# A change to a kernel

A Trainium2 kernel in Tile for eight cores. Each change is traced through the code before it is run; then its result is given, and at the end why.

## The kernel

This version passes the check below.

~~~python
import concourse.bass as bass
from concourse import mybir
DT = mybir.dt
BF = DT.bfloat16
F32 = DT.float32
A = mybir.ActivationFunctionType
ALU = mybir.AluOpType
X = mybir.AxisListType.X
C8 = ("core_a", "core_b", "hbm")
G = [list(range(8))]
SAFE = 1.0
def input_shard_spec():
    return {
        "ctx_4096": (None, C8, None),
        "L0_xattn_Wq": (None, C8),
        "L0_attn_dt_bias": (C8,),
        "L0_attn_D": (C8,),
        "L0_attn_norm_w": (C8,),
        "L0_attn_out_proj_w": (None, C8),
        "L0_ffn_W_e": (None, None, C8),
        "L0_ffn_b_e": (None, C8),
    }
def kernel(tc, ins, outs):
    with tc.sbuf_pool(name="sb", bufs=1) as sb, tc.psum_pool(name="ps", bufs=1) as ps:
        with tc.manual_schedule():
            body(tc, ins, outs, sb, ps)
def body(tc, ins, outs, sb, ps):
    nc = tc.nc
    V, S, P, T = nc.vector, nc.scalar, nc.gpsimd, nc.tensor
    out = outs[0]
    def after(inst, on, why):
        tc.add_manual_dep(
            inst.ins,
            on.ins.name,
            mybir.DependencyInfo(mybir.DependencyClass.Sync, mybir.DependencyReason.DATA),
            reason=why,
        )
    def tile(name, shape, dtype=BF):
        return sb.tile(shape, dtype, name=name)
    def bank(b, name, shape, dtype=F32):
        return ps.tile(list(shape), dtype, name=name, offset=b * 2048)
    tcount = [0]
    def pt_(name, shape=(128, 1024), dtype=BF):
        tcount[0] += 1
        return bank(4 + tcount[0] % 2, name, shape, dtype)
    ctx = tile("ctx", [128, 2, 512])
    wk = tile("wk", [128, 4, 128])
    wv = tile("wv", [128, 4, 128])
    xs = tile("x", [128, 512])
    wq = tile("wq", [128, 4, 64])
    wo = tile("wo", [128, 4, 512])
    ctx_rows = ins["ctx_4096"][0].rearrange("(a p) d -> p a d", p=128)
    nc.sync.dma_start(out=ctx[:, 0, :], in_=ctx_rows[:, 0, :])
    nc.scalar.dma_start(out=ctx[:, 1, :], in_=ctx_rows[:, 1, :])
    nc.sync.dma_start(out=xs[:], in_=ins["x"][0])
    S.preload_act_table_set("natural_log_exp_and_others")
    nc.scalar.dma_start(out=wk[:], in_=ins["L0_xattn_Wk"].rearrange("(p a) d -> p a d", a=4))
    nc.scalar.dma_start(out=wv[:], in_=ins["L0_xattn_Wv"].rearrange("(p a) d -> p a d", a=4))
    nc.scalar.dma_start(out=wq[:], in_=ins["L0_xattn_Wq"].rearrange("(p a) d -> p a d", a=4))
    pid = nc.sync.partition_id()
    inw = ins["L0_attn_in_proj_w"]
    winx = tile("winx", [128, 8, 512])
    wing = tile("wing", [128, 8, 512])
    winbc = tile("winbc", [128, 2, 512])
    wdt = tile("wdt", [128, 512])
    cwr = tile("cwr", [10, 512])
    cbr = tile("cbr", [128, 1280])
    smr = tile("smr", [128, 32])
    nwr = tile("nwr", [128, 128])
    wop = tile("wop", [128, 4, 1024])
    we = tile("we", [128, 8, 4, 64])
    wg = tile("wg", [128, 4, 8])
    ber = tile("ber", [1, 512])
    bgr = tile("bgr", [1, 8])
    x_rows = inw[8192:16384].rearrange("(g i p) d -> g p i d", g=8, i=8)
    g_rows = inw[0:8192].rearrange("(g i p) d -> g p i d", g=8, i=8)
    bc_rows = inw[16384:18432].rearrange("(b g p) d -> g p b d", b=2, g=8)
    dt_rows = inw[18432:18560].rearrange("(g h) d -> g h d", g=8)
    cw_ = ins["L0_attn_conv_w"]
    cb_ = ins["L0_attn_conv_b"]
    opw = ins["L0_attn_out_proj_w"].rearrange("(b p) c -> p b c", p=128)
    def load(dst, src):
        return nc.sync.dma_start(out=dst, in_=src)
    def load_rows(dst, rows, i0, n):
        return load(dst[:, i0 : i0 + n, :], rows[bass.ds(pid, 1), :, i0 : i0 + n, :][0])
    load_rows(winx, x_rows, 0, 4)
    load(cwr[0:8, :], cw_[0:8192].rearrange("(g i p) o k -> g i (p o k)", g=8, i=8)[bass.ds(pid, 1)][0])
    load(cwr[8:10, :], cw_[8192:10240].rearrange("(b g p) o k -> g b (p o k)", b=2, g=8)[bass.ds(pid, 1)][0])
    load_rows(winx, x_rows, 4, 4)
    junk = tile("junk", [128, 512])
    ident = tile("ident", [128, 128])
    identf = tile("identf", [128, 128], F32)
    tri = tile("tri", [128, 128])
    strict = tile("strict", [128, 128])
    onesf = tile("onesf", [128, 128], F32)
    ones = tile("ones", [128, 128])
    epsc = tile("epsc", [128, 1], F32)
    sel = tile("sel", [128, 16])
    diagD = tile("diagD", [128, 16, 128])
    vsnd = tile("vsnd", [128, 2, 8, 18])
    ksnd = tile("ksnd", [128, 258])
    blk = tile("blk", [128, 16])
    nblk = tile("nblk", [128, 4, 16])
    part = tile("part", [128, 514])
    hid = tile("hid", [128, 128], F32)
    negA = tile("negA", [128, 16], F32)
    xpre = tile("xpre", [128, 10, 131])
    kall = tile("kall", [128, 258])
    q_e = tile("q_e", [128, 512])
    q_o = tile("q_o", [128, 512])
    q16 = q_e[0:16, :].rearrange("p (r q) -> p r q", r=4)
    blk8 = tile("blk8", [128, 8], F32)
    me = tile("me", [128, 1], F32)
    mo = tile("mo", [128, 1], F32)
    V.memset(ones[:], 1.0)
    V.memset(junk[:], 0.0)
    V.memset(onesf[:], 1.0)
    V.memset(epsc[:], 1e-5)
    V.memset(vsnd[:, :, :, 16:18], 1.0)
    V.memset(ksnd[:, 257:258], 0.0)
    P.affine_select(ident[:], ones[:], [[-1, 128]], ALU.is_equal, 0.0, base=0, channel_multiplier=1)
    P.affine_select(tri[:], ones[:], [[1, 128]], ALU.is_ge, 0.0, base=0, channel_multiplier=-1)
    P.affine_select(strict[:], ones[:], [[-1, 128]], ALU.is_gt, 0.0, base=0, channel_multiplier=1)
    P.affine_select(identf[:], onesf[:], [[-1, 128]], ALU.is_equal, 0.0, base=0, channel_multiplier=1)
    P.iota(hid[:], [[-1, 128]], base=-1, channel_multiplier=0, allow_small_or_imprecise_dtypes=True)
    pidp = nc.gpsimd.partition_id()
    pidv = nc.vector.partition_id()
    P.tensor_copy(negA[:], hid[:, bass.ds(pidp * 16, 16)])
    P.tensor_copy(sel[:], ident[:, bass.ds(pidp * 16, 16)])
    P.memset(xpre[:, :, 0:3], 0.0)
    P.memset(cbr[:], 0.0)
    P.memset(smr[:], 0.0)
    P.memset(nwr[:], 0.0)
    P.memset(wdt[:], 0.0)
    V.tensor_reduce(blk[:], ident[:].rearrange("p (r i) -> p i r", i=16), axis=X, op=ALU.max)
    V.tensor_reduce(blk8[:], ident[:].rearrange("p (r i) -> p r i", i=16), axis=X, op=ALU.max)
    V.tensor_reduce(me[:], blk8[:, 0::2], axis=X, op=ALU.max)
    V.tensor_reduce(mo[:], blk8[:, 1::2], axis=X, op=ALU.max)
    P.tensor_scalar(
        nblk[:], blk[:].unsqueeze(1).to_broadcast([128, 4, 16]), -1.0 / 512, 0.0, op0=ALU.mult, op1=ALU.add
    )
    P.memset(part[:, 512:514], 0.0)
    def warm(n):
        jp = bank(7, "jp", [128, 128])
        for _ in range(n):
            T.matmul(jp[:], junk[:, 0:128], junk[:, 0:128], start=True, stop=True)
    warm(16)
    ctxT = tile("ctxT", [128, 4, 256])
    cps = [pt_("ctp"), pt_("ctp")]
    for r in range(2):
        for a in range(4):
            T.transpose(
                cps[a // 2][:, (a % 2) * 256 + r * 128 : (a % 2) * 256 + r * 128 + 128], ctx[:, r, a::4], ident[:]
            )
    st0 = tile("st0", [128, 6], F32)
    mv0 = tile("mv0", [128, 2], F32)
    rs0 = tile("rs0", [128, 1], F32)
    xcb = tile("xcb", [128, 512])
    V.bn_stats(st0[:], xs[:])
    S.copy(ctxT[:, 0:2, :].rearrange("p a k -> p (a k)"), cps[0][:, 0:512])
    V.tensor_copy(ctxT[:, 2:4, :].rearrange("p a k -> p (a k)"), cps[1][:, 0:512])
    warm(5)
    V.bn_aggr(mv0[:], st0[:])
    S.activation(rs0[:], mv0[:, 1:2], A.Ln, bias=epsc[:])
    S.activation(rs0[:], rs0[:], A.Exp, scale=-0.5)
    V.tensor_scalar(xcb[:], xs[:], mv0[:, 0:1], None, op0=ALU.subtract)
    kp = bank(0, "kp", [128, 256])[:]
    vp = bank(2, "vp", [128, 256])[:]
    for a in range(4):
        T.matmul(kp, wk[:, a, :], ctxT[:, a, :], start=a == 0, stop=a == 3)
    xp_ = pt_("xnp")
    for a in range(4):
        T.transpose(xp_[:, a * 128 : a * 128 + 128], xcb[:, a::4], ident[:])
    for r in range(2):
        for a in range(4):
            T.matmul(
                vp[:, r * 128 : r * 128 + 128],
                ctxT[:, a, r * 128 : r * 128 + 128],
                wv[:, a, :],
                start=a == 0,
                stop=a == 3,
            )
    V.tensor_reduce(ksnd[:, 256:257], kp, axis=X, op=ALU.max, apply_absolute_value=True)
    xcT = tile("xcT", [128, 4, 128])
    S.copy(xcT[:].rearrange("p a k -> p (a k)"), xp_[:, 0:512])
    S.copy(ksnd[:, 0:256], kp)
    gate_in = V.tensor_copy(vsnd[:, :, :, 0:16], vp.rearrange("p (r s d) -> p r s d", r=2, s=8))
    v16 = tile("v16", [128, 8, 2, 18])
    with tc.collective(replica_groups=G, shared_outs=[kall[:], v16[:]], sems=2) as cc:
        cc.remote_dma_broadcast_einops(kall[:], ksnd[:], remote_sem=cc.sems[0], rearrange="R (S p) f -> S (R p) f")
        cc.remote_dma_broadcast_einops(v16[:], vsnd[:], remote_sem=cc.sems[1], rearrange="R p a S d -> S p R a d")
        kv_trig = cc.last_trigger
        cc.wait_inc(cc.sems[0], 16, acquire=[kall[:]])
        cc.wait_inc(cc.sems[1], 16, acquire=[v16[:]])
    after(load_rows(winbc, bc_rows, 0, 2), gate_in, "behind the k/v exchange")
    load_rows(wing, g_rows, 0, 4)
    load(smr[0:1, 0:16], ins["L0_attn_dt_bias"][:].unsqueeze(0))
    load(smr[0:1, 16:32], ins["L0_attn_D"][:].unsqueeze(0))
    load(nwr[0:8, :], ins["L0_attn_norm_w"].rearrange("(i p) -> i p", p=128))
    load(wdt[0:16, :], dt_rows[bass.ds(pid, 1)][0])
    load_rows(wing, g_rows, 4, 4)
    load(wo[:], ins["L0_xattn_Wo"].rearrange("(a p) d -> p a d", p=128))
    load(cbr[0:1, 0:1024], cb_[0:8192].rearrange("(g c) -> g c", g=8)[bass.ds(pid, 1)])
    load(
        cbr[0:1, 1024:1280].rearrange("o (b c) -> o b c", b=2),
        cb_[8192:10240].rearrange("(b g c) -> g b c", b=2, g=8)[bass.ds(pid, 1)],
    )
    load(wop[:, :, 0:512], opw[:, :, 0:512])
    load(wop[:, :, 512:1024], opw[:, :, 512:1024])
    wxT = tile("wxT", [128, 8, 4, 128])
    wgT = tile("wgT", [128, 8, 4, 128])
    wbcT = tile("wbcT", [128, 2, 4, 128])
    wdtT = tile("wdtT", [128, 4, 16])
    woT = tile("woT", [128, 8, 514])
    wsum = tile("wsum", [128, 8], F32)
    woc = tile("woc", [128, 4, 512])
    nw = tile("nw", [128, 8], F32)
    smb = tile("smb", [128, 32], F32)
    diagw = tile("diagw", [128, 10, 4, 128])
    wjk = tile("wjk", [128, 512])
    wjv = tile("wjv", [128, 512])
    pcount = [0]
    def piece(name, shape=(128, 1024), dtype=BF):
        pcount[0] += 1
        return bank(6 + pcount[0] % 2, name, shape, dtype)
    def tr_rows(src, dst, i0, evac=True):
        tp = piece("wtp")
        for i in range(2):
            for a in range(4):
                o = (i * 4 + a) * 128
                T.transpose(tp[:, o : o + 128], src[:, i0 + i, a * 128 : a * 128 + 128], ident[:])
        if evac:
            V.tensor_copy(dst[:, i0 : i0 + 2].rearrange("p i a c -> p (i a c)"), tp[:])
        return tp
    def tr_small():
        tdt = bank(1, "tdt", (128, 104), F32)
        for a in range(4):
            T.matmul(tdt[:, a * 16 : a * 16 + 16], wdt[:, a * 128 : a * 128 + 128], ident[:, 0:16], start=True, stop=True)
        T.matmul(tdt[:, 64:72], nwr[:], ident[:, 0:8], start=True, stop=True)
        T.matmul(tdt[:, 72:104], ones[:], smr[:], start=True, stop=True)
        V.tensor_copy(wdtT[:].rearrange("p a h -> p (a h)"), tdt[:, 0:64])
        V.tensor_copy(nw[:], tdt[:, 64:72])
        V.tensor_copy(smb[:], tdt[:, 72:104])
    def wop_evac(c, tp, eng):
        if eng == "V":
            V.tensor_scalar(
                woT[:, c, 0:512], tp, nw[:, c : c + 1], 0.0, op0=ALU.mult, op1=ALU.add, accum_out=wsum[:, c : c + 1]
            )
        else:
            S.activation(woT[:, c, 0:512], tp, A.Copy, scale=nw[:, c : c + 1], accum_out=wsum[:, c : c + 1])
    def tr_wop(ci0, eng, bk, later=False, first=8):
        tp = bank(bk, "otp", (128, 2, 512), BF)
        def tr(n0, n1):
            for n in range(n0, n1):
                i, b = n // 4, n % 4
                T.transpose(
                    tp[:, i, b * 128 : b * 128 + 128],
                    wop[:, b, (ci0 + i) * 128 : (ci0 + i) * 128 + 128],
                    ident[:],
                )
        tr(0, first)
        def evac(i):
            wop_evac(ci0 + i, tp[:, i, :], eng[i])
        if first < 8:
            return evac, lambda: tr(first, 8)
        if later:
            return evac
        evac(0)
        evac(1)
    def diag(i):
        P.tensor_tensor(
            diagw[:, i],
            ident[:].unsqueeze(1).to_broadcast([128, 4, 128]),
            cw[:, :, i : i + 1].to_broadcast([128, 4, 128]),
            op=ALU.mult,
        )
    def wo_mean(a):
        V.tensor_scalar(
            wjv[:], wo[:, a, :], -1.0 / 512, 0.0, op0=ALU.mult, op1=ALU.add, accum_out=wom[:, a : a + 1]
        )
    def woc_(eng, a):
        eng.tensor_scalar(woc[:, a, :], wo[:, a, :], 1.0, wom[:, a : a + 1], op0=ALU.mult, op1=ALU.add)
    qp = [bank(1 + 2 * h, "qp", [128, 32]) for h in range(2)]
    for h in range(2):
        for a in range(4):
            T.matmul(qp[h][:], xcT[:, a, :], wq[:, a, h * 32 : h * 32 + 32], start=a == 0, stop=a == 3)
    qrep = tile("qrep", [128, 4, 8, 16])
    rs4 = tile("rs4", [128, 1], F32)
    cw = tile("cw", [128, 4, 10], F32)
    V.tensor_scalar(rs4[:], rs0[:], 0.25, None, op0=ALU.mult)
    def q_in(h):
        return qp[h][:].rearrange("p (r d) -> p r d", r=2).unsqueeze(2).to_broadcast([128, 2, 8, 16])
    V.tensor_scalar(qrep[:, 0:2], q_in(0), rs4[:, 0:1], None, op0=ALU.mult)
    S.activation(qrep[:, 2:4], q_in(1), A.Copy, scale=rs4[:, 0:1])
    wth = [bank((4, 6)[i], "wth", [128, 512], BF) for i in range(2)]
    for i in range(2):
        for a in range(4):
            T.transpose(wth[i][:, a * 128 : a * 128 + 128], winx[:, i, a * 128 : a * 128 + 128], ident[:])
    qt0 = [bank(h, "qt0", [128, 256], BF) for h in range(2)]
    def q_tr(dst, r):
        T.transpose(dst, qrep[:, r].rearrange("p s d -> p (s d)"), ident[:])
    for r in range(4):
        q_tr(qt0[r // 2][:, r % 2 * 128 : r % 2 * 128 + 128], r)
    qt1 = bank(6, "qt1", [128, 512], BF)
    for r in range(4):
        q_tr(qt1[:, r * 128 : r * 128 + 128], r)
    cwp = bank(5, "cwp", [128, 4, 10], BF)
    for j in range(4):
        T.transpose(cwp[:, j, :], cwr[:, j::4], ident[0:10, 0:10])
    wt2 = piece("wtp")
    def tr_2(i):
        for a in range(4):
            o = (i * 4 + a) * 128
            T.transpose(wt2[:, o : o + 128], winx[:, 2 + i, a * 128 : a * 128 + 128], ident[:])
    tr_2(0)
    mq = tile("mq", [128, 1], F32)
    mk = tile("mk", [128, 8], F32)
    bmax = tile("bmax", [128, 1], F32)
    flag = tile("flag", [1, 1], DT.int32)
    wom = tile("wom", [128, 4], F32)
    V.tensor_copy(wxT[:, 1].rearrange("p a c -> p (a c)"), wth[1][:])
    V.tensor_tensor(mk[:], blk8[:], kall[:, 256:257].to_broadcast([128, 8]), op=ALU.mult)
    S.activation(q_e[:, 0:256], qt0[0][:], A.Copy, scale=me[:, 0:1])
    V.tensor_scalar(q_e[:, 256:512], qt0[1][:], me[:, 0:1], None, op0=ALU.mult)
    S.copy(wxT[:, 0].rearrange("p a c -> p (a c)"), wth[0][:])
    V.tensor_copy(cw[:], cwp[:])
    for i in (8, 9, 0, 1, 2, 3):
        diag(i)
    groups = ((0, 0), (1, 0), (1, 1), (0, 1))
    sps = []
    def group(n):
        u, a = groups[n]
        q = q_e if u == 0 else q_o
        for e in (2 * n, 2 * n + 1):
            sps.append(bank(((e + 1) % 3) * 2, "sp", [128, 2, 512]))
        for i in range(4):
            rows = slice(32 * i, 32 * i + 32)
            T.matmul(
                sps[2 * n + i // 2][:, i % 2, :],
                kall[rows, a * 128 : a * 128 + 128],
                q[rows, :],
                start=True,
                stop=True,
            )
    def expo(sp, scale):
        pt = sb.tile([128, 2, 512], BF, name="pt", tag="pt", bufs=8)
        S.activation(
            pt[:].rearrange("p a q -> p (a q)"), sp[:].rearrange("p a q -> p (a q)"), A.Exp, scale=scale
        )
        return pt
    def pv(n, pt, blocks):
        for x in range(2):
            for r in range(4):
                T.matmul(
                    o_ps[:, r, :],
                    pt[:, x, r * 128 : r * 128 + 128],
                    v16[:, blocks[x][0], blocks[x][1], 0:17],
                    start=(n == 0 and x == 0 and r == 0),
                    stop=(n == 7 and x == 1),
                    skip_group_check=True,
                )
    group(0)
    tr_2(1)
    V.tensor_reduce(mq[:], qt1[:], axis=X, op=ALU.max, apply_absolute_value=True)
    V.tensor_scalar(q_o[:], qt1[:], mo[:, 0:1], None, op0=ALU.mult)
    bp = bank(1, "bp", [128, 8])
    def pv_(e):
        u, a = groups[e // 2]
        pv(e, pts[e], [(4 * (e % 2) + 2 * x + u, a) for x in range(2)])
    pts = []
    def ex(e):
        pts.append(expo(sps[e], 1.0))
    ex(0)
    T.matmul(bp[:], mq[:].to_broadcast([128, 128]), mk[:], start=True, stop=True)
    V.tensor_reduce(bmax[:], bp[:], axis=X, op=ALU.max)
    V.tensor_copy(wxT[:, 2:4].rearrange("p i a c -> p (i a c)"), wt2[:])
    tr_rows(winx, wxT, 4)
    V.tensor_scalar(flag[:], bmax[0:1, :], SAFE, None, op0=ALU.is_gt)
    group(1)
    ex(1)
    tr_rows(winx, wxT, 6)
    tr_rows(winbc, wbcT, 0)
    ex(2)
    group(2)
    tr_rows(wing, wgT, 0)
    ex(3)
    rv = nc.values_load(flag[0:1, 0:1], min_val=0, max_val=1)
    tr_rows(wing, wgT, 2)
    ex(4)
    group(3)
    tr_rows(wing, wgT, 4)
    ex(5)
    wo_mean(0)
    wo_mean(1)
    tr_rows(wing, wgT, 6)
    o_ps = bank(0, "o_ps", [128, 4, 17])
    tr_small()
    diag(4)
    woc_(P, 0)
    woc_(P, 1)
    ex(6)
    for e in range(6):
        pv_(e)
    ex(7)
    pv_(6)
    pv_(7)
    with tc.If(rv > 0):
        k17 = tile("k17", [17, 8, 256])
        q17 = tile("q17", [17, 512])
        nm = tile("nm", [128, 4, 17])
        mx = tile("mx", [128, 2], F32)
        V.memset(k17[:], 1.0)
        for hf in range(2):
            kf = bank(2 + hf * 2, "kf", [16, 4, 256])
            for i in range(4):
                R = hf * 4 + i
                T.matmul(kf[:, i, :], ident[:, R * 16 : R * 16 + 16], kall[:, 0:256], start=True, stop=True)
            V.tensor_copy(k17[0:16, hf * 4 : hf * 4 + 4, :], kf[:])
        V.memset(q17[:], 0.0)
        V.tensor_copy(q17[0:16, :], q_e[0:16, :])
        V.memset(nm[:], 0.0)
        for r in range(4):
            for hf in range(2):
                sp = bank(2 + hf * 2, "sp", [128, 2, 512])
                for i in range(2):
                    jj = hf * 4 + i * 2
                    T.matmul(
                        sp[:, i, :].rearrange("p (a k) -> p a k", a=2),
                        q16[:, r, :],
                        k17[0:16, jj : jj + 2, :],
                        start=True,
                        stop=True,
                    )
                V.tensor_reduce(mx[:, hf : hf + 1], sp[:].rearrange("p a q -> p (a q)"), axis=X, op=ALU.max)
            V.tensor_scalar(nm[:, r, 16:17], mx[:, 0:1], mx[:, 1:2], -1.0, op0=ALU.max, op1=ALU.mult)
            qm = bank(1, "qm", [17, 128])[:]
            T.matmul(qm, nm[:, r, :], ident[:], start=True, stop=True)
            V.tensor_tensor(
                q17[:, r * 128 : r * 128 + 128], q17[:, r * 128 : r * 128 + 128], qm, op=ALU.add
            )
        oT = bank(1, "oT", [17, 512])
        for j in range(8):
            sp = bank(2 + (j % 2) * 2, "sp", [128, 2, 512])
            for a in range(2):
                T.matmul(sp[:, a, :], k17[:, j, a * 128 : a * 128 + 128], q17[:], start=True, stop=True)
            pt = expo(sp, 1.0)
            for a in range(2):
                T.matmul(oT[:], v16[:, j, a, 0:17], pt[:, a, :], start=j + a == 0, stop=j + a == 8)
        oTs = tile("oTs", [17, 512], F32)
        V.tensor_copy(oTs[:], oT[:])
        for r in range(4):
            T.matmul(
                o_ps[:, r, :], oTs[:, r * 128 : r * 128 + 128], identf[0:17, 0:17], start=True, stop=True,
                skip_group_check=True,
            )
    attn_snd = tile("attn_snd", [128, 64])
    rl = tile("rl", [128, 4], F32)
    V.reciprocal(rl[:], o_ps[:, :, 16])
    V.tensor_tensor(
        attn_snd[:].rearrange("p (r d) -> p r d", r=4),
        o_ps[:, :, 0:16],
        rl[:].unsqueeze(2).to_broadcast([128, 4, 16]),
        op=ALU.mult,
    )
    attnG = tile("attnG", [128, 8, 64])
    with tc.collective(replica_groups=G, shared_outs=[attnG[:]], sems=1) as cc:
        cc.remote_dma_broadcast_einops(attnG[:], attn_snd[:], remote_sem=cc.sems[0], repeat="R p f -> S p R f")
        ag_trig = cc.last_trigger
        cc.wait_inc(cc.sems[0], 16, acquire=[attnG[:]])
    after(
        load(we[:], ins["L0_ffn_W_e"].rearrange("e (a p) c -> p e a c", a=4)), ag_trig, "behind the attention gather"
    )
    load(wg[:], ins["L0_ffn_W_gate"].rearrange("(a p) e -> p a e", a=4))
    load(ber[:].rearrange("o (e c) -> o e c", e=8), ins["L0_ffn_b_e"][:].unsqueeze(0))
    load(bgr[:], ins["L0_ffn_b_gate"][:].unsqueeze(0))
    for i in (5, 6, 7):
        diag(i)
    def diag_D(q4):
        P.tensor_tensor(
            diagD[:, q4 * 4 : q4 * 4 + 4, :],
            ident[:].unsqueeze(1).to_broadcast([128, 4, 128]),
            smb[:, 16 + q4 * 4 : 20 + q4 * 4].unsqueeze(2).to_broadcast([128, 4, 128]),
            op=ALU.mult,
        )
    diag_D(0)
    x1cp = [bank(4 + hf, "x1cp", [128, 2, 128]) for hf in range(2)]
    for c in range(4):
        T.matmul(
            x1cp[c // 2][:, c % 2, :],
            xcb[:, c * 128 : c * 128 + 128],
            ident[:],
            start=c % 2 == 0,
            stop=False,
            skip_group_check=True,
        )
    for a in (2, 3):
        S.activation(wjk[:], wo[:, a, :], A.Copy, scale=-1.0 / 512, accum_out=wom[:, a : a + 1])
    evac_0 = tr_wop(0, "VV", 7, True)
    woc_(V, 2)
    woc_(V, 3)
    evac_0(0)
    evac_0(1)
    evac_2 = tr_wop(2, "VV", 6, True)
    attnT = tile("attnT", [128, 4, 128])
    aflat = attnG[:].rearrange("p r d -> p (r d)")
    for h in range(2):
        atp = bank(2 + h, "atp", [128, 2, 128], BF)
        for i in range(2):
            a = h * 2 + i
            T.transpose(atp[:, i, :], aflat[:, a * 128 : a * 128 + 128], ident[:])
        if h == 0:
            S.copy(attnT[:, 0:2, :], atp[:])
        else:
            V.tensor_copy(attnT[:, 2:4, :], atp[:])
    evac_4 = tr_wop(4, "SV", 1, True)
    evac_2(0)
    evac_2(1)
    evac_4(0)
    x1cT = tile("x1cT", [128, 4, 128])
    sqx = tile("sqx", [128, 4, 128])
    for dch in range(4):
        for a in range(4):
            T.matmul(
                x1cp[dch // 2][:, dch % 2, :],
                woc[:, a, dch * 128 : dch * 128 + 128],
                attnT[:, a, :],
                start=False,
                stop=a == 3,
                skip_group_check=True,
            )
    V.tensor_copy(x1cT[:, 0:2, :], x1cp[0][:])
    S.copy(x1cT[:, 2:4, :], x1cp[1][:])
    V.tensor_tensor(sqx[:, 0:2, :], x1cT[:, 0:2, :], x1cT[:, 0:2, :], op=ALU.mult)
    S.activation(sqx[:, 2:4, :], x1cp[1][:], A.Square)
    evac_4(1)
    tr_wop(6, "VV", 0)
    attO = tile("attO", [128, 4, 16])
    V.tensor_copy(attO[:], attnT[:, :, bass.ds(pidv * 16, 16)])
    x1cs = tile("x1cs", [128, 4, 16])
    V.tensor_copy(x1cs[:], x1cT[:, :, bass.ds(pidv * 16, 16)])
    V.tensor_copy(woT[:, :, 512], wsum[:])
    vB = bank(6, "vB", [128, 129])
    bcp = bank(2, "bcp", [128, 272])
    xpp = [bank(3 + hf, "xpp", [128, 4, 128]) for hf in range(2)]
    def wcol(w, i, c):
        return w[:, i, c, :]
    def x_pe(i0, i1):
        for i in range(i0, i1):
            for a in range(4):
                T.matmul(xpp[i // 4][:, i % 4, :], wcol(wxT, i, a), x1cT[:, a, :], start=a == 0, stop=a == 3)
    def bc_pe(i):
        for a in range(4):
            T.matmul(bcp[:, i * 128 : i * 128 + 128], wcol(wbcT, i, a), x1cT[:, a, :], start=a == 0, stop=a == 3)
    bc_pe(0)
    for a in range(4):
        T.matmul(vB[:, 128:129], sqx[:, a, :], ones[:, 0:1], start=a == 0, stop=a == 3)
    for a in range(4):
        T.matmul(vB[:, 0:128], ones[:], sqx[:, a, :], start=a == 0, stop=a == 3)
    for a in range(4):
        T.matmul(bcp[:, 256:272], x1cT[:, a, :], wdtT[:, a, :], start=a == 0, stop=a == 3)
    bc_pe(1)
    lnv = tile("lnv", [128, 129], F32)
    rB = tile("rB", [128, 129], F32)
    S.activation(lnv[:], vB[:], A.Ln, scale=1.0 / 512, bias=epsc[:])
    S.activation(rB[:], lnv[:], A.Exp, scale=-0.5)
    rBc = rB[:, 0:128]
    x_pe(0, 6)
    z = tile("z", [128, 16], F32)
    zm = tile("zm", [128, 16], F32)
    ez = tile("ez", [128, 16], F32)
    lz = tile("lz", [128, 16], F32)
    dtl = tile("dtl", [128, 16], F32)
    dtt = tile("dtt", [128, 16], F32)
    dA = tile("dA", [128, 16], F32)
    hT = tile("hT", [128, 4, 128])
    P.tensor_tensor(hT[:], x1cT[:], rBc.unsqueeze(1).to_broadcast([128, 4, 128]), op=ALU.mult)
    V.scalar_tensor_tensor(z[:], bcp[:, 256:272], rB[:, 128:129], smb[:, 0:16], op0=ALU.mult, op1=ALU.add)
    V.tensor_scalar(zm[:], z[:], 80.0, None, op0=ALU.min)
    S.activation(ez[:], zm[:], A.Exp)
    S.activation(lz[:], ez[:], A.Ln, bias=1.0)
    S.preload_act_table_set("exp_and_others")
    def xpre_evac(dst, src, n):
        V.tensor_tensor(
            xpre[:, dst : dst + n, 3:131],
            src,
            rBc.unsqueeze(1).to_broadcast([128, n, 128]),
            op=ALU.mult,
        )
    xpre_evac(8, bcp[:, 0:256].rearrange("p (i t) -> p i t", i=2), 2)
    bcu = bank(1, "bcu", [128, 2, 128])
    for i in range(2):
        T.matmul(bcu[:, i, :], cbr[:, 1024 + i * 128 : 1152 + i * 128], ones[:], start=True, stop=False)
        for j in range(4):
            T.matmul(bcu[:, i, :], diagw[:, 8 + i, j, :], xpre[:, 8 + i, j : j + 128], start=False, stop=j == 3)
    for i in range(6, 8):
        for a in range(4):
            T.matmul(xpp[1][:, i - 4, :], wcol(wxT, i, a), hT[:, a, :], start=a == 0, stop=a == 3)
    V.scalar_tensor_tensor(dtl[:], z[:], 0.001, lz[:], op0=ALU.max, op1=ALU.max)
    V.scalar_tensor_tensor(dA[:], dtl[:], 100.0, negA[:], op0=ALU.min, op1=ALU.mult)
    drhs = tile("drhs", [128, 16, 128])
    for q4 in (2, 3):
        P.tensor_tensor(
            drhs[:, q4 * 4 : q4 * 4 + 4, :],
            tri[:].unsqueeze(1).to_broadcast([128, 4, 128]),
            dA[:, q4 * 4 : q4 * 4 + 4].unsqueeze(2).to_broadcast([128, 4, 128]),
            op=ALU.mult,
        )
    for q4 in (1, 2, 3):
        diag_D(q4)
    def drhs_v(h0, h1):
        for h in range(h0, h1):
            V.tensor_scalar(drhs[:, h, :], tri[:], dA[:, h : h + 1], None, op0=ALU.mult)
    bcs = tile("bcs", [128, 2, 128])
    bct = tile("bct", [128, 2, 128])
    gm = tile("gm", [128, 128])
    S.activation(bct[:], bcu[:], A.Tanh, scale=0.5)
    drhs_v(0, 4)
    V.scalar_tensor_tensor(bcs[:], bct[:], 1.0, bcu[:], op0=ALU.add, op1=ALU.mult)
    drhs_v(4, 8)
    S.copy(xpre[:, 6:8, 3:131], xpp[1][:, 2:4, :])
    xpre_evac(0, xpp[0][:], 4)
    xpre_evac(4, xpp[1][:, 0:2, :], 2)
    V.tensor_scalar(dtt[:], dtl[:], 100.0, None, op0=ALU.min)
    Lm = tile("Lm", [128, 16, 128])
    def seg(q4):
        sg = bank((5, 5, 6, 6)[q4], "sg", [128, 512])
        T.matmul(
            sg[:],
            strict[:],
            drhs[:, q4 * 4 : q4 * 4 + 4, :].rearrange("p h l -> p (h l)"),
            start=True,
            stop=True,
        )
        S.activation(Lm[:, q4 * 4 : q4 * 4 + 4, :].rearrange("p h l -> p (h l)"), sg[:], A.Exp)
    xt = tile("xt", [128, 1024])
    xdt = tile("xdt", [128, 1024])
    up = [bank(3 + hf, "up", [128, 512]) for hf in range(2)]
    def conv_pe(c):
        u = up[c // 4][:, c % 4 * 128 : c % 4 * 128 + 128]
        T.matmul(u, ones[:], cbr[:, c * 128 : c * 128 + 128], start=True, stop=False)
        for j in range(4):
            T.matmul(u, xpre[:, c, j : j + 128], diagw[:, c, j, :], start=False, stop=j == 3)
    def conv_silu(hf):
        S.activation(xt[:, hf * 512 : hf * 512 + 512], up[hf][:], A.Silu)
    def times_dt(eng, h0, n):
        def heads(t):
            return t[:, h0 * 64 : (h0 + n) * 64].rearrange("p (h c) -> p h c", h=n)
        eng.tensor_tensor(
            heads(xdt), heads(xt), dtt[:, h0 : h0 + n].unsqueeze(2).to_broadcast([128, n, 64]), op=ALU.mult
        )
    gtp = [bank(hf, "gtp", [128, 4, 128]) for hf in range(2)]
    sg2 = tile("sg2", [128, 8, 128])
    def gate_pe(i0, i1):
        for i in range(i0, i1):
            for a in range(4):
                T.matmul(gtp[i // 4][:, i % 4, :], wcol(wgT, i, a), hT[:, a, :], start=a == 0, stop=a == 3)
    def gate_silu(hf):
        S.activation(sg2[:, hf * 4 : hf * 4 + 4, :], gtp[hf][:], A.Silu)
    def mask(q4):
        V.tensor_tensor(
            Lm[:, q4 * 4 : q4 * 4 + 4, :],
            Lm[:, q4 * 4 : q4 * 4 + 4, :],
            gm[:].unsqueeze(1).to_broadcast([128, 4, 128]),
            op=ALU.mult,
        )
    seg(0)
    gate_pe(0, 2)
    seg(2)
    gate_pe(2, 4)
    seg(1)
    gp = bank(2, "gp", [128, 128])
    T.matmul(gp[:], bcs[:, 0, :], bcs[:, 1, :], start=True, stop=True)
    V.scalar_tensor_tensor(gm[:], gp[:], 0.25, tri[:], op0=ALU.mult, op1=ALU.mult)
    seg(3)
    S.preload_act_table_set("silu_and_others")
    for q4 in (0, 2, 1, 3):
        mask(q4)
    for c in range(4):
        conv_pe(c)
    conv_silu(0)
    for c in range(4, 8):
        conv_pe(c)
    conv_silu(1)
    gate_pe(4, 8)
    gate_silu(0)
    gate_silu(1)
    S.preload_act_table_set("natural_log_exp_and_others")
    times_dt(V, 0, 4)
    times_dt(P, 4, 4)
    times_dt(P, 12, 4)
    times_dt(V, 8, 4)
    x2p = bank(2, "x2p", [16, 512])
    yg = tile("yg", [128, 8, 128])
    sq = tile("sq", [128, 8, 128])
    yp = [bank(3 + hf, "yp", [128, 4, 128]) for hf in range(2)]
    def y_pe(hf):
        for i in range(4):
            ci = hf * 4 + i
            for e in range(2):
                h = ci * 2 + e
                o = yp[hf][e * 64 : e * 64 + 64, i, :]
                T.matmul(o, xt[:, h * 64 : h * 64 + 64], diagD[:, h, :], start=True, stop=False, skip_group_check=True)
                T.matmul(o, xdt[:, h * 64 : h * 64 + 64], Lm[:, h, :], start=False, stop=True, skip_group_check=True)
    def y_out(hf):
        for c0 in (0, 2):
            sl = slice(hf * 4 + c0, hf * 4 + c0 + 2)
            V.tensor_tensor(yg[:, sl, :], yp[hf][:, c0 : c0 + 2, :], sg2[:, sl, :], op=ALU.mult)
        if hf == 0:
            S.activation(sq[:, 0:4, :], yg[:, 0:4, :], A.Square)
        else:
            S.activation(sq[:, 4:6, :], yg[:, 4:6, :], A.Square)
            V.tensor_tensor(sq[:, 6:8, :], yg[:, 6:8, :], yg[:, 6:8, :], op=ALU.mult)
    y_pe(0)
    y_out(0)
    y_pe(1)
    y_out(1)
    ssp = bank(1, "ssp", [128, 1])
    op_ = [bank((5, 0)[i], "op", [128, 256 + i]) for i in range(2)]
    for ci in range(8):
        if ci == 6:
            for c in range(8):
                T.matmul(ssp[:], sq[:, c, :], ones[:, 0:1], start=c == 0, stop=c == 7)
        for i in range(2):
            T.matmul(
                op_[i][:], yg[:, ci, :], woT[:, ci, i * 256 : i * 257 + 256], start=ci == 0, stop=ci == 7
            )
    x2c = bank(6, "x2c", [128, 4, 16])
    T.matmul(x2c[:], ident[:], x1cs[:], start=True, stop=False, skip_group_check=True)
    T.matmul(x2p[:], sel[:], xs[:], start=True, stop=False)
    for a in range(4):
        T.matmul(x2p[:], attO[:, a, :], wo[:, a, :], start=False, stop=False)
    warm(4)
    rg = tile("rg", [128, 1], F32)
    S.activation(rg[:], ssp[:], A.Ln, scale=1.0 / 1024, bias=epsc[:])
    S.activation(rg[:], rg[:], A.Exp, scale=-0.5)
    V.tensor_scalar(part[:, 0:256], op_[0][:], rg[:, 0:1], None, op0=ALU.mult)
    S.activation(part[:, 256:513], op_[1][:], A.Copy, scale=rg[:, 0:1])
    rs_in = tile("rs_in", [128, 514])
    with tc.collective(replica_groups=G, shared_outs=[rs_in[:]], sems=1) as cc:
        cc.remote_dma_broadcast_einops(rs_in[:], part[:], remote_sem=cc.sems[0], rearrange="R (S p) f -> S (R p) f")
        cc.wait_inc(cc.sems[0], 16, acquire=[rs_in[:]])
    T.matmul(
        x2c[:], rs_in[:, 512:513].to_broadcast([128, 128]), nblk[:], start=False, stop=False, skip_group_check=True
    )
    for a in range(4):
        T.matmul(
            x2c[:, a, :], rs_in[:, a * 128 : a * 128 + 128], blk[:], start=False, stop=True, skip_group_check=True
        )
    T.matmul(x2p[:], blk[:], rs_in[:, 0:512], start=False, stop=True)
    sq2 = tile("sq2", [128, 64])
    ln2 = tile("ln2", [128, 16], F32)
    rs2 = tile("rs2", [128, 16], F32)
    vps = bank(4, "vps", [128, 16])
    S.activation(sq2[:], x2c[:].rearrange("p a t -> p (a t)"), A.Square)
    for a in range(4):
        T.matmul(vps[:], ones[:], sq2[:, a * 16 : a * 16 + 16], start=a == 0, stop=a == 3)
    S.activation(ln2[:], vps[:], A.Ln, scale=1.0 / 512, bias=epsc[:])
    S.activation(rs2[:], ln2[:], A.Exp, scale=-0.5)
    x2b = tile("x2b", [16, 512])
    h2s = tile("h2s", [128, 64])
    V.tensor_copy(x2b[:], x2p[:])
    V.tensor_tensor(
        h2s[:].rearrange("p (t a) -> p a t", a=4),
        x2c[:],
        rs2[:].unsqueeze(1).to_broadcast([128, 4, 16]),
        op=ALU.mult,
    )
    h2G = tile("h2G", [128, 8, 64])
    x2G = tile("x2G", [128, 512])
    with tc.collective(replica_groups=G, shared_outs=[h2G[:], x2G[:]], sems=2) as cc:
        cc.remote_dma_broadcast_einops(h2G[:], h2s[:], remote_sem=cc.sems[0], repeat="R p f -> S p R f")
        cc.remote_dma_broadcast_einops(x2G[:], x2b[:], remote_sem=cc.sems[1], repeat="R p f -> S (R p) f")
        cc.wait_inc(cc.sems[0], 16, acquire=[h2G[:]])
        cc.wait_inc(cc.sems[1], 16, acquire=[x2G[:]])
    h2f = h2G[:].rearrange("p r f -> p (r f)")
    lgp = bank(1, "lgp", [128, 8])
    T.matmul(lgp[:], ones[0:1, :], bgr[:], start=True, stop=False)
    eg = ((0, 4), (4, 6), (6, 8))
    ep = [bank((0, 3, 4)[i], "ep", [128, e1 - e0, 64]) for i, (e0, e1) in enumerate(eg)]
    for i, (e0, e1) in enumerate(eg):
        T.matmul(ep[i][:], ones[0:1, :], ber[:, e0 * 64 : e1 * 64], start=True, stop=False)
    warm(20)
    for a in range(4):
        T.matmul(lgp[:], h2f[:, a::4], wg[:, a, :], start=False, stop=a == 3)
    for i in (0, 2, 1):
        e0, e1 = eg[i]
        for a in range(4):
            T.matmul(ep[i][:], h2f[:, a::4], we[:, e0:e1, a, :], start=False, stop=a == 3)
    m8 = tile("m8", [128, 8], F32)
    wsel = tile("wsel", [128, 8], F32)
    V.max(m8[:], lgp[:])
    V.tensor_scalar(wsel[:], lgp[:], m8[:, 1:2], 0.5, op0=ALU.is_ge, op1=ALU.mult)
    ye = tile("ye", [128, 8, 64])
    yo = bank(5, "yo", [128, 64])
    for e in (6, 7):
        S.activation(ye[:, e, :], ep[2][:, e - 6, :], A.Relu, scale=wsel[:, e : e + 1])
    for i in range(2):
        e0, e1 = eg[i]
        V.scalar_tensor_tensor(
            ye[:, e0:e1, :],
            ep[i][:],
            0.0,
            wsel[:, e0:e1].unsqueeze(2).to_broadcast([128, e1 - e0, 64]),
            op0=ALU.max,
            op1=ALU.mult,
        )
    for e in (0, 1, 2, 3, 6, 7, 4, 5):
        T.matmul(yo[:], ident[:], ye[:, e, :], start=e == 0, stop=e == 5)
    osnd = tile("osnd", [128, 64])
    V.tensor_tensor(osnd[:], yo[:], x2G[:, bass.ds(pidv * 64, 64)], op=ALU.add)
    og = tile("og", [128, 8, 64])
    with tc.collective(replica_groups=G, shared_outs=[og[:]], sems=1) as cc:
        cc.remote_dma_broadcast_einops(og[:], osnd[:], remote_sem=cc.sems[0], repeat="R p f -> S p R f")
        cc.wait_inc(cc.sems[0], 16, acquire=[og[:]])
    nc.sync.dma_start(out=out[0], in_=og[:].rearrange("p r c -> p (r c)"))
~~~

## The check

Each version is built for the chip and then run in the instruction-level simulator with its race detector on. The run must end, and the outputs must be finite and agree with the reference within bounds. A version can fail by a data race, a semaphore race, a deadlock, NaN or inf, wrong values, a read of memory that it has not written, or a refusal by the build. The simulator fills memory that was never written with NaN and refuses most reads of bytes that still belong to an earlier tile. Tile gives a tile its slot at its first write; tiles of one tag take their slots in the order in which the code first writes them, while other ready work may be reordered; a deadlock over slots is found when the kernel is built.

## Change 1, to the kernel above

~~~diff
--- before.py
+++ after.py
@@ -8,7 +8,7 @@
 X = mybir.AxisListType.X
 C8 = ("core_a", "core_b", "hbm")
 G = [list(range(8))]
-SAFE = 1.0
+SAFE = 75.0
 def input_shard_spec():
     return {
         "ctx_4096": (None, C8, None),
@@ -109,7 +109,7 @@
     q_e = tile("q_e", [128, 512])
     q_o = tile("q_o", [128, 512])
     q16 = q_e[0:16, :].rearrange("p (r q) -> p r q", r=4)
-    blk8 = tile("blk8", [128, 8], F32)
+    blk8 = tile("blk8", [128, 8])
     me = tile("me", [128, 1], F32)
     mo = tile("mo", [128, 1], F32)
     V.memset(ones[:], 1.0)
@@ -301,9 +301,16 @@
         T.transpose(dst, qrep[:, r].rearrange("p s d -> p (s d)"), ident[:])
     for r in range(4):
         q_tr(qt0[r // 2][:, r % 2 * 128 : r % 2 * 128 + 128], r)
-    qt1 = bank(6, "qt1", [128, 512], BF)
-    for r in range(4):
-        q_tr(qt1[:, r * 128 : r * 128 + 128], r)
+    qsq = tile("qsq", [128, 4, 16], F32)
+    qn = tile("qn", [128, 4], F32)
+    qm_ = tile("qm", [128, 1], F32)
+    mk = tile("mk", [128, 8])
+    V.tensor_tensor(qsq[:], qrep[:, :, 0, :], qrep[:, :, 0, :], op=ALU.mult)
+    V.tensor_reduce(qn[:], qsq[:], axis=X, op=ALU.add)
+    V.tensor_reduce(qm_[:], qn[:], axis=X, op=ALU.max)
+    V.tensor_tensor(mk[:], blk8[:], kall[:, 256:257].to_broadcast([128, 8]), op=ALU.mult)
+    kb = bank(2, "kb", [128, 8])
+    T.matmul(kb[:], kall[:, 256:257].to_broadcast([128, 128]), mk[:], start=True, stop=True)
     cwp = bank(5, "cwp", [128, 4, 10], BF)
     for j in range(4):
         T.transpose(cwp[:, j, :], cwr[:, j::4], ident[0:10, 0:10])
@@ -313,24 +320,27 @@
             o = (i * 4 + a) * 128
             T.transpose(wt2[:, o : o + 128], winx[:, 2 + i, a * 128 : a * 128 + 128], ident[:])
     tr_2(0)
-    mq = tile("mq", [128, 1], F32)
-    mk = tile("mk", [128, 8], F32)
-    bmax = tile("bmax", [128, 1], F32)
+    kmax = tile("kmax", [128, 1], F32)
+    qmax = tile("qmax", [128, 1], F32)
+    safe = tile("safe", [128, 1], F32)
+    q_es = tile("q_es", [128, 512])
     flag = tile("flag", [1, 1], DT.int32)
     wom = tile("wom", [128, 4], F32)
-    V.tensor_copy(wxT[:, 1].rearrange("p a c -> p (a c)"), wth[1][:])
-    V.tensor_tensor(mk[:], blk8[:], kall[:, 256:257].to_broadcast([128, 8]), op=ALU.mult)
     S.activation(q_e[:, 0:256], qt0[0][:], A.Copy, scale=me[:, 0:1])
     V.tensor_scalar(q_e[:, 256:512], qt0[1][:], me[:, 0:1], None, op0=ALU.mult)
     S.copy(wxT[:, 0].rearrange("p a c -> p (a c)"), wth[0][:])
+    V.tensor_copy(wxT[:, 1].rearrange("p a c -> p (a c)"), wth[1][:])
+    V.tensor_reduce(kmax[:], kb[:], axis=X, op=ALU.max)
     V.tensor_copy(cw[:], cwp[:])
+    qb = bank(0, "qb", [128, 128])
+    T.matmul(qb[:], qm_[:].to_broadcast([128, 128]), identf[:], start=True, stop=True)
     for i in (8, 9, 0, 1, 2, 3):
         diag(i)
     groups = ((0, 0), (1, 0), (1, 1), (0, 1))
     sps = []
     def group(n):
         u, a = groups[n]
-        q = q_e if u == 0 else q_o
+        q = (q_e if n == 0 else q_es) if u == 0 else q_o
         for e in (2 * n, 2 * n + 1):
             sps.append(bank(((e + 1) % 3) * 2, "sp", [128, 2, 512]))
         for i in range(4):
@@ -360,22 +370,24 @@
                     skip_group_check=True,
                 )
     group(0)
+    qt1 = bank(6, "qt1", [128, 512], BF)
+    for r in range(4):
+        q_tr(qt1[:, r * 128 : r * 128 + 128], r)
     tr_2(1)
-    V.tensor_reduce(mq[:], qt1[:], axis=X, op=ALU.max, apply_absolute_value=True)
-    V.tensor_scalar(q_o[:], qt1[:], mo[:, 0:1], None, op0=ALU.mult)
-    bp = bank(1, "bp", [128, 8])
+    V.tensor_reduce(qmax[:], qb[:], axis=X, op=ALU.max)
+    V.tensor_scalar(safe[:], kmax[:], qmax[:, 0:1], SAFE * SAFE, op0=ALU.mult, op1=ALU.is_le)
+    V.tensor_scalar(q_o[:], qt1[:], mo[:, 0:1], safe[:, 0:1], op0=ALU.mult, op1=ALU.mult)
     def pv_(e):
         u, a = groups[e // 2]
         pv(e, pts[e], [(4 * (e % 2) + 2 * x + u, a) for x in range(2)])
     pts = []
     def ex(e):
-        pts.append(expo(sps[e], 1.0))
+        pts.append(expo(sps[e], safe[:, 0:1] if e < 2 else 1.0))
     ex(0)
-    T.matmul(bp[:], mq[:].to_broadcast([128, 128]), mk[:], start=True, stop=True)
-    V.tensor_reduce(bmax[:], bp[:], axis=X, op=ALU.max)
     V.tensor_copy(wxT[:, 2:4].rearrange("p i a c -> p (i a c)"), wt2[:])
     tr_rows(winx, wxT, 4)
-    V.tensor_scalar(flag[:], bmax[0:1, :], SAFE, None, op0=ALU.is_gt)
+    V.tensor_scalar(flag[:], safe[0:1, :], 0.5, None, op0=ALU.is_lt)
+    V.tensor_scalar(q_es[:], q_e[:], safe[:, 0:1], None, op0=ALU.mult)
     group(1)
     ex(1)
     tr_rows(winx, wxT, 6)
~~~

### Trace

1. Hunks in order.
 - `SAFE` goes from 1.0 to 75.0.
 - `blk8` becomes bf16 [128,8].
 - The early `qt1` (bank 6) leaves. In come `qsq`, `qn`, `qm_`, an earlier bf16 `mk`, and a matmul into `kb` (bank 2, [128,8]).
 - `mq`, the old `mk` and `bmax` leave. `kmax`, `qmax`, `safe`, `q_es` arrive, the `wxT[:, 1]` copy moves down, `kmax` is reduced from `kb`, and `qb` (bank 0, [128,128]) is a matmul of `qm_` with `identf`.
 - `group` picks `q_e` only for n=0, else `q_es` where u=0.
 - `qt1` (bank 6) is written after `group(0)`; `bp` (bank 1) leaves; `safe` and a new `q_o` are formed.
 - `ex` scales by `safe` for e<2; `flag` and `q_es` are computed after `tr_rows(winx, wxT, 4)`.

2. Does bf16 `blk8` break a consumer or a precision check? It is `V.tensor_reduce(blk8[:], ident..., op=ALU.max)` over values 0 and 1, exact in bf16, and a max is not an accumulation. `me` and `mo` remain F32, so `scale=me[:, 0:1]` still gets an F32 pointer. `mk = blk8 * kall[:, 256]` multiplies by 0 or 1 and stays exact.

3. Query norm operands. `qrep[:, :, 0, :]` has shape [128,4,16], matching `qsq`. The first two heads are written by V and the others by S, both earlier in the code. `qn` sums 16 squares into F32 [128,4]; `qm_` takes the max over four into [128,1]. Each is written before its reader under the same name. The SBUF tile named "qm" and the later PSUM tile "qm" are in different pools, so they share no slot. These same-engine reads in V need waits; Tile generates them from the tile accesses, and `manual_schedule` only leaves the order as written. Closed.

4. `kb` matmul: stationary `kall[:, 256:257].to_broadcast([128, 128])` and moving `mk`, both bf16, contraction over 128 partitions. Result: kb[m,r] = sum over the 16 rows of rank r of kmax squared, the same on every m. `kall` arrives as `(R p) f`, so partition R*16+p matches `blk8`. Column 256 is sent in `ksnd` and acquired by `cc.wait_inc(cc.sems[0], 16, acquire=[kall[:]])`, above this point. So the new PE reader comes after the acquire.

5. `qb` matmul: F32 `qm_` broadcast and F32 `identf`, dtypes alike. qb[m,n] = qm_[n] for all m, N=128, 512 bytes, inside bank 0. `identf` is fully written by `P.affine_select`. Then `qmax` is the largest query norm squared, on every partition. Legal and defined.

6. Can the PSUM slots make a cycle? A tile's release depends on all its accessors, even ones written later, so each prior tile's readers must not wait on PE work behind the new write.
 - `kb`, bank 2: prior `vp`, read by `gate_in`, which precedes the exchange. PE also waits for `mk` on V, behind `qm_`, and those need only `qrep`. No loop.
 - `cwp`, bank 5: prior `xnp`, copied by S earlier. `wt2`, bank 7: prior `jp`.
 - `qb`, bank 0: prior `qt0[0]`, read by S into `q_e[:, 0:256]`, which needs `qt0` and `me` only.
 - `group(0)`: e=0 gives ((0+1)%3)*2=2, banks 2-3, prior `kb` (read by `kmax`) and `qp[1]` (read by S). e=1 gives banks 4-5, prior `wth[0]` and `cwp`. V reaches `cwp` through the right half of `q_e`, the `wxT[:, 1]` copy, `kmax`, `cw`, and S copies `wth[0]`; all their inputs were issued by PE earlier.

7. After `group(0)`: `qt1` goes to bank 6, prior `wth[1]`, whose only reader is the V copy now ahead of `kmax`. V then does `qmax` (needs `qb`), `safe`, `q_o` (needs `qt1`). S does `ex(0)` after `safe`. V waits on no exponential here. `tr_rows(winx, wxT, 4)` is the second `piece`: pcount 2, bank 6, prior `qt1`, read by `q_o` alone. V's evacuation of `wt2` stands before that, fed by `tr_2(1)`, which PE issues earlier. No loop.

8. Later groups. `group(1)`: e=2 takes banks 0-1, prior `qb` (read by `qmax`) and `qt0[1]`; e=3 takes 2-3, prior `sps[0]`, read by `ex(0)`. A middle trip, `group(2)`: e=4 takes banks 4-5 after `ex(1)`, e=5 takes 0-1 after `ex(2)`; both exponentials are already written. Last, `group(3)`: e=6 takes 2-3 after `ex(3)`, e=7 takes 4-5 after `ex(4)`. `pts` has eight buffers for e=0..7. Removing `bp` drops a bank 1 user and leaves no reader behind: `bmax` and `mq` occur nowhere else.

9. Bank conflicts: the Trainium skill's PSUM page says different engines on one bank and quadrant collide even at different addresses. Does a new tile share a bank with a live one? `kb` is alone in bank 2 from `vp` until `group(0)`, `qb` alone in bank 0 between `qt0[0]` and `sps[2]`, `qt1` alone in bank 6. Each handover is a tile dependence, so no pair stays unordered.

10. Is `safe` legal? `V.tensor_scalar(safe[:], kmax[:], qmax[:, 0:1], SAFE * SAFE, op0=ALU.mult, op1=ALU.is_le)` has one F32 pointer and one immediate; the result is 1.0 or 0.0. `q_o` uses two pointers, both F32; the Trainium skill's VectorE page requires two [P,1] scalars of one dtype, which holds. It reads one PSUM tensor. On ACT, `scale=safe[:, 0:1]` is an F32 [128,1] pointer, an allowed form. `flag` is int32 0 or 1, within `values_load` limits.

11. Where does each group get its gate? Group 0 uses `q_e` ungated, and e=0,1 get scale `safe`. Groups 1 and 2 have u=1 and use gated `q_o`. Group 3 has u=0 and uses `q_es`, written before it. So with safe=0 every exponent is exp(0)=1, finite, and the `tc.If` block recomputes `o_ps`. That block reads `q_e`, still ungated, so it sees true queries. Closed.

12. Does SAFE=75 admit overflow or wrong softmax? Cauchy-Schwarz: |q·k| <= ||q|| ||k|| <= 75, since kmax bounds each component over a rank's keys and both norms use the bf16 values actually multiplied. exp(75) is about 3.7e32; times 2048 keys about 7.6e35, below 3.4e38, and bf16 has the same exponent range. The smallest sum, 2048*exp(-75), is near 5e-30, a normal number for `V.reciprocal`. The inputs' size is not printed, so the fast path may now run where the fallback ran before. Is it right? For e, `i` = 2*(e%2)+x and the row slice 32i holds ranks 2i and 2i+1; masking leaves R=2i+u=4*(e%2)+2x+u, exactly the block in `pv_`. Accumulation: only n=0,x=0,r=0 starts, clearing the bank, and other r columns overwrite then add. Eight e times two x covers 16 blocks of 128 keys. Values agree.

13. Added SBUF: `q_es` 1 KiB and under half a KiB otherwise; growth is small, sum skipped.

14. Weighing: no fault found. The riskiest new access is `qb` in bank 0 between `qt0[0]` and `sps[2]`; it closes because `V.tensor_reduce(qmax[:], qb[:], ...)` stands before `group(1)` and waits for nothing behind it. The residual doubt is the fast path's accuracy on unseen inputs. The forecast is a pass.

Verdict before the run: it passes the check (chance of passing: 88 in 100).

### Result

The version passed the check.

## Why change 1 passed

A near version produced NaN or inf:

~~~text
concourse.bass_interp.WorkerFailure: Worker process crashed during simulation: 2 (exit code 1), 3 (exit code 1), 4 (exit code 1), 5 (exit code 1), 6 (exit code 1), 7 (exit code 1)
Worker 2 raised bass_rust.NonfiniteError: dt.float32@sp_351_set:[[1024, 128], [1, 1024]]_acted has 64000 nonfinite elements, 48.828125%
(The other workers' errors are in this exception's `raised`, and on stderr.)
~~~

From that version to this one (the hunks that bear on the fault; 4 others are left out):

~~~diff
--- before.py
+++ after.py
@@ -9,5 +9,5 @@
 C8 = ("core_a", "core_b", "hbm")
 G = [list(range(8))]
-SAFE = 1.0
+SAFE = 75.0
 def input_shard_spec():
     return {
@@ -361,8 +371,11 @@
                 )
     group(0)
+    qt1 = bank(6, "qt1", [128, 512], BF)
+    for r in range(4):
+        q_tr(qt1[:, r * 128 : r * 128 + 128], r)
     tr_2(1)
-    V.tensor_reduce(mq[:], qt1[:], axis=X, op=ALU.max, apply_absolute_value=True)
-    V.tensor_scalar(q_o[:], qt1[:], mo[:, 0:1], None, op0=ALU.mult)
-    bp = bank(1, "bp", [128, 8])
+    V.tensor_reduce(qmax[:], qb[:], axis=X, op=ALU.max)
+    V.tensor_scalar(safe[:], kmax[:], qmax[:, 0:1], SAFE * SAFE, op0=ALU.mult, op1=ALU.is_le)
+    V.tensor_scalar(q_o[:], qt1[:], mo[:, 0:1], safe[:, 0:1], op0=ALU.mult, op1=ALU.mult)
     def pv_(e):
         u, a = groups[e // 2]
@@ -370,11 +383,10 @@
     pts = []
     def ex(e):
-        pts.append(expo(sps[e], 5000.0))
+        pts.append(expo(sps[e], safe[:, 0:1] if e < 2 else 1.0))
     ex(0)
-    T.matmul(bp[:], mq[:].to_broadcast([128, 128]), mk[:], start=True, stop=True)
-    V.tensor_reduce(bmax[:], bp[:], axis=X, op=ALU.max)
     V.tensor_copy(wxT[:, 2:4].rearrange("p i a c -> p (i a c)"), wt2[:])
     tr_rows(winx, wxT, 4)
-    V.tensor_scalar(flag[:], bmax[0:1, :], SAFE, None, op0=ALU.is_gt)
+    V.tensor_scalar(flag[:], safe[0:1, :], 0.5, None, op0=ALU.is_lt)
+    V.tensor_scalar(q_es[:], q_e[:], safe[:, 0:1], None, op0=ALU.mult)
     group(1)
     ex(1)
~~~

The place most open to failure is the exponential without a subtracted maximum, since raising `SAFE` from 1.0 to 75.0 keeps that path's result for larger scores. The line that holds it is `pts.append(expo(sps[e], safe[:, 0:1] if e < 2 else 1.0))`. `safe` is 1 only where `kmax` times `qmax` is at most 75*75 = 5625, so a score is at most 75 by Cauchy-Schwarz. exp(75) is about 3.7e32, and 2048 keys sum to at most about 7.6e35, inside fp32. Otherwise `safe` is 0: it scales the first two exponentials and zeroes `q_o` and `q_es`, so all give exp(0) = 1, and the `tc.If` block recomputes `o_ps`.

The near version wrote `expo(sps[e], 5000.0)`. Its guard only raised `flag`; it did not gate that activation, which runs before any branch. At 5000 a score above about 0.018 overflows fp32. The message names an activated `sp` tile with 64000 of 131072 elements nonfinite (48.8%), which fits scores of both signs; that split is likely, not shown. The kernel before change 1 has the same call with 1.0. The deciding rule is arithmetic from the code; the message confirms that the ungated activation went nonfinite, and does not test the bound of 75.

On a chip. No chip run of this version is shown, and a pass in the simulator leaves that open.

The trace in hindsight. Steps 11 and 12 decided it: every exponential is either bounded by 75 or zeroed.
Step 6 is false in one clause, on `mk` and `qm_`: "those need only `qrep`". `mk` reads `blk8` and `kall[:, 256:257]`, so it also needs the k exchange. No cycle follows, because the sends stand earlier.
The bank sequence 2, 4, 0, 2, 4, 0, 2, 4 for e=0..7, 5625, 7.6e35 and about 5e-30 recount correctly.
The pass settles the slot-cycle doubt and agreement on the test inputs. It does not show which softmax path ran. Step 12 rightly marked the input size as not printed.

To carry over. When a softmax guard's threshold or scale changes, bound the argument of every exponential issued before the branch, for both guard results.
